# Graph attention layer, gated edge-MLP message layer, both with normalisation

A Trainium2 kernel in raw Bass, and a series of changes to it. Each change is traced through the code, then its result is given.

Each engine runs its own instruction stream, and explicit semaphores order every hand-over between them. The first phase projects 49 node blocks into `T` and `hi_d`, then takes the edges in 70 groups of up to three 512-edge quads: the tensor engine forms sums, logits and aggregates, the vector engine does the leaky maximum, the segment scans and the additions into `acc`, and the scalar engine copies out of PSUM and takes exponentials. A middle loop of seven turns divides by the softmax sums, adds `x`, normalises and writes `y_d`. A second edge loop of 208 quads in four rotating slots computes gated edge messages and aggregates them, and a last loop of seven turns applies the output weights, normalises and stores `out`.

## The inputs

The reference program's inputs, by name, type and shape:

~~~text
x: float32 [6250, 128]
src: int32 [106250]
dst: int32 [106250]
edge_attr_64: float32 [106250, 64]
edge_weight: float32 [106250]
L0_gnn_w1: float32 [128, 128]
L0_gnn_w2: float32 [128, 128]
L0_gnn_a: float32 [1, 128]
L1_gnn_We1: float32 [64, 128]
L1_gnn_be1: float32 [128]
L1_gnn_We2: float32 [128, 128]
L1_gnn_be2: float32 [128]
L1_gnn_Wt: float32 [1, 128]
L1_gnn_bt: float32 [128]
L1_gnn_Wn1: float32 [256, 128]
L1_gnn_bn1: float32 [128]
L1_gnn_Wn2: float32 [128, 128]
L1_gnn_bn2: float32 [128]
~~~

## The kernel

This version passes the check below. Parts that the changes do not touch are left out, as marked.

~~~python
from contextlib import ExitStack
import concourse.bass as bass
from concourse import mybir
ALU = mybir.AluOpType
ACT = mybir.ActivationFunctionType
F32 = mybir.dt.float32
BF16 = mybir.dt.bfloat16
I32 = mybir.dt.int32
P = 128
C = 128
NODES = 6250
EDGES = 106250
HEADS = 8
HC = C // HEADS
EC = 64
NB = -(-NODES // P)
NCH = 7
NC = NB // NCH
QE = 512
NQ = -(-EDGES // QE)
QP = NQ // 2
TAIL = EDGES - (NQ - 1) * QE
GQ, GT = 3, 12
NG = -(-NQ // GQ)
LASTQ = NQ - (NG - 1) * GQ
W = 64
NP = 6400
HALO = 2
BT = GT + 2 * HALO
LT_TILES = (NG - 1) * GT + BT
NO_NODE = 30000
BIG = float(2 ** 100)
EPS = 1e-5
RB = 4
assert NCH * NC == NB and 2 * QP == NQ and NQ % RB == 0
def is_int(v):
    return isinstance(v, int)
def need(eng, sem, value):
    if is_int(value) and value <= 0:
        return
    eng.wait_ge(sem, value)
def build(nc, x, src, dst, attr, ew, w1, w2, a, We1, be1, We2, be2, Wt, bt, Wn1, bn1, Wn2, bn2,
          hi_d, y_d, rel_d, scan_d, out):
    with ExitStack() as ctx:
        def sb(name, shape, dt=F32):
            return ctx.enter_context(nc.sbuf_tensor(name, shape, dt))
        def sem(name):
            return ctx.enter_context(nc.semaphore(name))
        T = sb("T", [P, 2 * NB, 3, C], BF16)
        acc = sb("acc", [P, 2, NP])
        L = sb("L", [P, 3, BT * HEADS])
        G = sb("G", [P, 3, GT * C])
# ... lines 53 to 56 left out
        V = sb("V", [P, GQ, QE])
        E = sb("E", [P, GQ, QE])
        Dsc = sb("Dsc", [BT, 3, P + 1])
        X16 = sb("X16", [BT, P])
        XH = sb("XH", [HEADS, P])
# ... lines 62 to 66 left out
        XM = sb("XM", [P, P])
        EXT = sb("EXT", [P, P])
        EXs = sb("EXs", [P, GT * HEADS])
        R64 = sb("R64", [P, NQ * 4])
        IDX = sb("IDX", [P, NQ * 4], I32)
# ... lines 72 to 96 left out
        TF = T[:, :, :, :].rearrange("p b k c -> p (b k c)").bitcast(F32)
# ... lines 98 to 105 left out
        DR = V[0:QP, 0:2, :]
        DS = oh2[0:QP, 0:2 * QE].rearrange("p (k e) -> p k e", k=2)
# ... lines 108 to 116 left out
        CW = NCH * C
# ... lines 118 to 138 left out
        ps = [ctx.enter_context(nc.psum_tensor(f"ps{i}", [P, 512], F32)) for i in range(8)]
        s_w = sem("weights_loaded")
        s_col = sem("columns_loaded")
        s_x = sem("x_loaded")
        s_fill = sem("fills_done")
        s_e = sem("edge_lists_loaded")
        s_row = sem("base_row_loaded")
# ... lines 146 to 152 left out
        s_hh = sem("projections_ready")
        s_hic = sem("hi_copied")
        s_h1 = sem("hj_first_parts")
        s_hr = sem("hj_remainders")
# ... lines 157 to 172 left out
        s_log = sem("logits_ready")
        s_lc = sem("logits_copied")
        s_lt = sem("logits_transposed")
        s_lx = sem("links_spread")
        s_mask = sem("links_ready")
        s_r1 = sem("first_scan_done")
        s_sh1 = sem("carry_down_ready")
# ... lines 180 to 182 left out
        s_r4 = sem("fourth_scan_done")
        s_xm = sem("max_subtracted")
        s_exp = sem("exponentials_ready")
        s_ext = sem("exponentials_transposed")
        s_exs = sem("exponentials_copied")
        s_oh = sem("window_onehots_ready")
        s_msg = sem("messages_ready")
        s_agg = sem("aggregates_ready")
        s_acc = sem("aggregates_added")
        s_m = {n: sem("mid_" + n) for n in ("dx", "den", "rec", "gat", "gT", "xs", "st", "mv", "ve", "sd", "rs", "x1",
                                            "xT", "xTc", "x1c", "y", "ys", "cl")}
        s_mx = sem("mid_x_loaded")
        s_mr = sem("mid_last_rows_loaded")
# ... lines 196 to 199 left out
        s_b = {n: sem("edge_" + n) for n in ("at", "atc", "h1", "r1", "ef", "tw", "efs", "z", "zs", "h", "oh",
                                             "agg", "acc", "idx", "cl")}
        s_f = {n: sem("last_" + n) for n in ("ac", "o", "xs", "st", "mv", "ve", "sd", "rs", "x2")}
        s_out = sem("output_written")
        s_passed = {n: sem("waits_passed_" + n) for n in ("sp", "pool", "pe", "dve")}
        ctx.enter_context(nc.allow_non_contiguous_dma(reason="a few hundred words in all"))
        block = ctx.enter_context(nc.Block())
        def pair_of(pair, part, blocks):
            flat = T[:, :, :, :].rearrange("p b k c -> p b (k c)")
            if is_int(pair):
                return flat[:, 4 * pair:4 * pair + 2 * blocks:2, part * C:(part + 1) * C]
            return flat[:, bass.ds(4 * pair, blocks, 2), part * C:(part + 1) * C]
        def passed(eng, name):
            eng.sem_inc(s_passed[name], 1)
        def quads(g):
            return LASTQ if is_int(g) and g == NG - 1 else GQ
        def run_steps(eng, step):
            for g in range(3):
                step(g, g % 3, g // 3)
            turns = (NG - 1 - 3) // 3 - 1
            with_loop = 3 + 3 * turns
            with eng.Fori(0, turns) as k:
                for i in range(3):
                    step(3 * k + 3 + i, i, k + 1)
            for g in range(with_loop, NG + 2):
                step(g, g % 3, g // 3)
        def stage(g, lag):
            if is_int(g):
                return g - lag if 0 <= g - lag < NG else None
            return g - lag
        def later(q, lag):
            if is_int(q):
                return q - lag if 0 <= q - lag < NQ else None
            return q - lag
        def slot(r, k, lag):
            d = r - lag
            return d % RB, k + d // RB
        def run_edges(eng, edge):
            for q in range(RB):
                edge(q, q, 0)
            with eng.Fori(1, NQ // RB - 1) as k:
                for r in range(RB):
                    edge(k * RB + r, r, k)
            for q in range(NQ - RB, NQ + 4):
                edge(q, q % RB, q // RB)
        @block.sync
        def _(sp):
            sp.dma_start(W12[:, 0:C], w1).then_inc(s_w, 16)
            sp.dma_start(W12[:, C:2 * C], w2).then_inc(s_w, 16)
            FB = NB - 1
            for c in range(NC):
                b1 = min((c + 1) * NCH, FB)
                sp.dma_start(xN[:, c * NCH:b1, :],
                             x[c * NCH * P:b1 * P, :].rearrange("(b p) c -> p b c", p=P)).then_inc(s_x, 16)
            sp.wait_ge(s_fill, 9)
            sp.dma_start(xN[0:NODES - FB * P, FB, :], x[FB * P:NODES, :]).then_inc(s_x, 16)
            for lst, t in ((dst, D4i), (src, S4i)):
                sp.dma_start(t[:, 0, :], lst[0:QP * QE].rearrange("(p e) -> p e", e=QE)).then_inc(s_e, 16)
                sp.dma_start(t[0:QP - 1, 1, :],
                             lst[QP * QE:(NQ - 1) * QE].rearrange("(p e) -> p e", e=QE)).then_inc(s_e, 16)
                sp.dma_start(t[QP - 1:QP, 1, 0:TAIL],
                             lst[(NQ - 1) * QE:EDGES].rearrange("(p e) -> p e", p=1)).then_inc(s_e, 16)
            sp.dma_start(P4i[0:1, 0, 1:QE], dst[0:QE - 1].rearrange("(p e) -> p e", p=1)).then_inc(s_e, 16)
            sp.dma_start(P4i[1:QP, 0, :],
# ... lines 264 to 288 left out
            with sp.Fori(0, NB // 8) as k:
                for r in range(4):
                    sp.wait_ge(s_hic, 4 * k + r + 1)
                    sp.dma_start(hi_d[bass.ds((k * 8 + r * 2) * P, 2 * P), :].rearrange("(b p) c -> p b c", p=P),
                                 hiS[:, r, :, :]).then_inc(s_hw[r], 16)
            sp.wait_ge(s_hic, NB // 2 + 1)
            sp.dma_start(hi_d[(NB - 1) * P:NB * P, :], hiS[:, 0, 0, :]).then_inc(s_hw[0], 16)
            sp.wait_ge(s_h3, NB // 2 + 1)
# ... lines 297 to 299 left out
            def step(g, s, n):
                f = stage(g, 0)
                if f is not None:
                    need(sp, s_ohT, GQ * (f - 2))
                    cnt = quads(f) * QE
                    sp.dma_start(Dbc[:, s, 0:cnt],
                                 rel_d[bass.ds(f * (GQ * QE), cnt)].rearrange("(o e) -> o e", o=1)
                                 .to_broadcast([P, cnt])).then_inc(s_db[s], 16)
                    need(sp, s_lx, f - 2)
                    passed(sp, "sp")
                    sp.dma_start(Dsc[:, s, :], bass.AP(scan_d.tensor, f * (GT * P), [[P, BT], [1, P + 1]])
                                 ).then_inc(s_ds[s], 16)
            run_steps(sp, step)
            sp.wait_ge(s_acc, 2 * NQ)
            with sp.Fori(0, NC - 1) as c:
                sp.wait_ge(s_m["xs"], c)
                sp.dma_start(xc, x[bass.ds(c * CW, CW), :].rearrange("(b p) c -> p b c", p=P)).then_inc(s_mx, 16)
                sp.wait_ge(s_m["ys"], c + 1)
                sp.dma_start(y_d[bass.ds(c * CW, CW), :].rearrange("(b p) c -> p b c", p=P), yS).then_inc(s_yw, 16)
            r0 = (NC - 1) * CW
            sp.wait_ge(s_m["xs"], NC - 1)
            sp.dma_start(xc[0:NODES - FB * P, NCH - 1, :], x[FB * P:NODES, :]).then_inc(s_mr, 16)
            sp.wait_ge(s_mr, 16)
            sp.dma_start(xc[:, 0:NCH - 1, :],
                         x[r0:FB * P, :].rearrange("(b p) c -> p b c", p=P)).then_inc(s_mx, 16)
            sp.wait_ge(s_m["ys"], NC)
            sp.dma_start(y_d[r0:NB * P, :].rearrange("(b p) c -> p b c", p=P), yS).then_inc(s_yw, 16)
            def load(q, r, last=False):
# ... lines 328 to 336 left out
                e0 = q * QE
                sp.wait_ge(s_b["cl"], 1)
                sp.dma_start(atB[:, r, 0:full * EC].rearrange("p (t c) -> p t c", c=EC),
                             attr[e0:e0 + full * P, :].rearrange("(t p) c -> p t c", p=P)).then_inc(s_at[r], 16)
# ... lines 341 to 351 left out
            with sp.Fori(0, NC - 1) as c:
                sp.wait_ge(s_f["x2"], c + 1)
                sp.dma_start(out[bass.ds(c * CW, CW), :].rearrange("(b p) c -> p b c", p=P), yS).then_inc(s_out, 16)
            sp.wait_ge(s_f["x2"], NC)
            sp.dma_start(out[r0:FB * P, :].rearrange("(b p) c -> p b c", p=P), yS[:, 0:NCH - 1, :]).then_inc(s_out, 16)
            sp.dma_start(out[FB * P:NODES, :], yS[0:NODES - FB * P, NCH - 1, :]).then_inc(s_out, 16)
# ... lines 358 to 390 left out
            def step(g, s, n):
                f = stage(g, 0)
                if f is None:
                    return
                pool.wait_ge(s_idx, f + 1)
                need(pool, s_msg, f - 2)
                passed(pool, "pool")
                for t in range(quads(f) * 4):
                    pool.indirect_dma_start(
                        out=G[:, s, t * C:(t + 1) * C], out_offset=None, in_=hi_d[:, :],
                        in_offset=bass.IndirectOffsetOnAxis(ap=idx[:, s, t:t + 1], axis=0)).then_inc(s_g[s], 16)
            run_steps(pool, step)
            pool.wait_ge(s_yw, 16 * NC)
            def gather_y(q, r):
                pool.wait_ge(s_b["idx"], q + 1)
                need(pool, s_b["zs"], q - RB + 1)
                passed(pool, "pool")
                for t in range(4):
                    pool.indirect_dma_start(
                        out=Yb[:, r, t * C:(t + 1) * C], out_offset=None, in_=y_d[:, :],
                        in_offset=bass.IndirectOffsetOnAxis(ap=idx[:, r, t:t + 1], axis=0)).then_inc(s_gy[r], 16)
# ... lines 412 to 416 left out
        U = ps[0:3]
# ... lines 418 to 420 left out
        def _(act):
            for c in range(NC):
                act.wait_ge(s_xt, c + 1)
                for i, w_ in ((0, 4), (1, 3)):
                    act.activation(xT[:, c * CW + i * 512:c * CW + i * 512 + w_ * P], ps[i][:, 0:w_ * P],
                                   ACT.Copy).then_inc(s_xtc, 1)
            def second_part(pair, r, blocks=2):
                act.wait_ge(s_hr, pair + 1)
                act.activation(pair_of(pair, 1, blocks), hjr[:, r, 0:blocks, :], ACT.Copy).then_inc(s_h2, 1)
            def first_parts(pair, r, k, blocks=2):
                act.wait_ge(s_hh, pair + 1)
                need(act, s_hw[r], 16 * k)
                src_ = ps[2 + r][:, 0:blocks * 2 * C].rearrange("p (b h c) -> p b h c", b=blocks, h=2)
                act.activation(hiS[:, r, 0:blocks, :], src_[:, :, 0, :], ACT.Copy).then_inc(s_hic, 1)
                act.activation(pair_of(pair, 0, blocks), src_[:, :, 1, :], ACT.Copy).then_inc(s_h1, 1)
            for r in range(4):
                first_parts(r, r, 0)
# ... lines 438 to 446 left out
            def stage_idx(f, s):
                cnt = quads(f) * 4
                act.activation(idx[:, s, 0:cnt], IDX[:, bass.ds(f * GT, cnt)], ACT.Copy).then_inc(s_idx, 1)
# ... lines 450 to 452 left out
            def step(g, s, n):
                f, b = stage(g, 0), stage(g, 1)
                nq = quads(f) if f is not None else 0
                def scaled(j):
                    act.wait_ge(s_u, f * GQ + j + 1)
                    need(act, s_lk, (f - 1) * GQ + j + 1)
                    act.activation(V[:, j, :], U[j][:, :], ACT.Copy, scale=0.3).then_inc(s_v, 1)
                def keep(j):
                    act.wait_ge(s_log, f * GQ + j + 1)
                    logit = Lp[:, j * 32:(j + 1) * 32]
                    half = HALO * HEADS
                    if j == 0 and (not is_int(f) or f):
                        act.activation(L[:, (s - 1) % 3, BT * HEADS - half:BT * HEADS], logit[:, 0:half], ACT.Copy)
                    if j == GQ - 1:
                        act.activation(L[:, (s + 1) % 3, 0:half], logit[:, half:2 * half], ACT.Copy)
                    act.activation(L[:, s, half + j * 32:half + (j + 1) * 32], logit, ACT.Copy).then_inc(s_lc, 1)
                def links():
                    if b is None:
                        return
                    act.wait_ge(s_lx, b + 1)
                    need(act, s_r4, b)
                    act.activation(link[:, :], LTp[:, P:2 * P + 1], ACT.Copy, scale=BIG).then_inc(s_mask, 1)
                for j in range(nq):
                    scaled(j)
                    if j == 1:
                        keep(0)
                        links()
                        if not is_int(f) or f + 3 < NG:
                            stage_idx(f + 3, s)
                if nq <= 1:
                    if nq:
                        keep(0)
                    links()
                for j in range(1, nq):
                    keep(j)
                if b is not None:
                    act.wait_ge(s_xm, b + 1)
                    need(act, s_ext, b)
                    act.activation(EXT[:, :], XM[:, :], ACT.Exp).then_inc(s_exp, 1)
                    act.wait_ge(s_ext, b + 1)
                    need(act, s_agg, GQ * b)
                    act.activation(EXs[:, :], EXp[:, HALO * HEADS:(HALO + GT) * HEADS], ACT.Copy).then_inc(s_exs, 1)
            run_steps(act, step)
            with act.Fori(0, NC) as c:
# ... lines 497 to 503 left out
            def stage_b(q, r):
                act.activation(idx[:, r, 0:4], IDX[:, bass.ds(q * 4, 4)], ACT.Copy).then_inc(s_b["idx"], 1)
            for q in range(RB):
                stage_b(q, q)
            def edge(q, r, k):
                z, e, h = later(q, 3), later(q, 2), later(q, 1)
                if z is not None:
                    act.wait_ge(s_b["zs"], z + 1)
                    need(act, s_b["agg"], z)
                    act.activation(hS, zS, ACT.Relu).then_inc(s_b["h"], 1)
                    if not is_int(z) or z + RB < NQ:
                        stage_b(z + RB, (r - 3) % RB)
                if e is not None:
                    rr, kk = slot(r, k, 2)
                    act.wait_ge(s_ew[rr], 16 * (kk + 1))
                    need(act, s_b["efs"], e)
                    act.activation(twS, ewB[:, rr, :], ACT.Sigmoid, bias=cols[:, 4:5],
                                   scale=cols[:, 3:4]).then_inc(s_b["tw"], 1)
                if h is not None:
                    act.wait_ge(s_b["h1"], h + 1)
                    need(act, s_b["ef"], h)
                    act.activation(r1S, ps[1][:, :], ACT.Relu, bias=cols[:, 1:2]).then_inc(s_b["r1"], 1)
            run_edges(act, edge)
            act.wait_ge(s_b["acc"], 2 * NQ)
            with act.Fori(0, NC) as c:
                act.wait_ge(s_f["o"], c)
                act.activation(gat, accH[:, bass.ds(c * CW, CW)], ACT.Copy).then_inc(s_f["ac"], 1)
                act.activation(rec[0:1, :], accN[:, bass.ds(c * CW, CW)], ACT.Copy).then_inc(s_f["ac"], 1)
                act.wait_ge(s_f["ve"], c + 1)
                act.activation(sd[:, :], ve[:, :], ACT.Sqrt).then_inc(s_f["sd"], 1)
        @block.vector
        def _(dve):
            steps = [0]
            def settled(ins):
                steps[0] += 1
                ins.then_inc(s_own, 1)
                dve.wait_ge(s_own, steps[0])
            dve.memset(xN[:, NB - 1, :], 0.0).then_inc(s_fill, 1)
            settled(dve.memset(P4i[:, :, :], NO_NODE))
            dve.memset(D4i[:, 1, :], NO_NODE).then_inc(s_fill, 1)
            dve.memset(S4i[:, 1, :], 0).then_inc(s_fill, 1)
            dve.memset(P4i[0:1, 0, 0:1], -1).then_inc(s_fill, 1)
            dve.memset(T[W:P, 2 * NB - 1, :, :], 0.0).then_inc(s_fill, 1)
            dve.memset(front[:, :], -1.0).then_inc(s_fill, 1)
            dve.memset(back[:, :], -1.0).then_inc(s_fill, 1)
            dve.memset(xT[:, NB * C:NP], 0.0).then_inc(s_fill, 1)
            dve.memset(L[:, :, :], 0.0).then_inc(s_fill, 1)
            dve.wait_ge(s_c, 6)
            dve.wait_ge(s_c2, 9)
# ... lines 553 to 568 left out
            for i in range(16):
# ... lines 570 to 572 left out
                dve.tensor_copy(to, ps[6 + i % 2][:, 0:QP]).then_inc(s_etc, 1)
            def remainder(pair, r, blocks=2):
                dve.wait_ge(s_h1, pair + 1)
                hj = ps[2 + r][:, 0:blocks * 2 * C].rearrange("p (b h c) -> p b h c", b=blocks, h=2)[:, :, 1, :]
                dve.tensor_tensor(hjr[:, r, 0:blocks, :], hj, pair_of(pair, 0, blocks),
                                  ALU.subtract).then_inc(s_hr, 1)
            def third_part(pair, r, blocks=2):
                dve.wait_ge(s_h2, pair + 1)
                dve.tensor_tensor(pair_of(pair, 2, blocks), hjr[:, r, 0:blocks, :], pair_of(pair, 1, blocks),
                                  ALU.subtract).then_inc(s_h3, 1)
            for r in range(4):
# ... lines 584 to 597 left out
            def block_onehot(f, s, n, j):
                if j == 0:
                    dve.wait_ge(s_db[s], 16 * (n + 1))
                need(dve, s_u, (f - 1) * GQ + j + 1)
                dve.tensor_scalar(ohT[:, j, :], Dbc[:, s, j * QE:(j + 1) * QE], pF[:, 0:1], None,
                                  ALU.is_equal).then_inc(s_ohT, 1)
            for j in range(GQ):
                block_onehot(0, 0, 0, j)
            def step(g, s, n):
# ... lines 607 to 609 left out
                def leaky(j):
                    if j >= nq:
                        return
                    dve.wait_ge(s_v, f * GQ + j + 1)
                    need(dve, s_log, (f - 1) * GQ + j + 1)
                    dve.tensor_tensor(E[:, j, :], U[j][:, :], V[:, j, :], ALU.max).then_inc(s_lk, 1)
                def add(j):
                    if p is None or j >= quads(p):
                        return
                    dve.wait_ge(s_agg, p * GQ + j + 1)
                    need(dve, s_acc, 2 * (p * GQ + j))
                    base = dve.value_load(baseR[0:1, bass.ds(p * GQ + j, 1)], min_val=0, max_val=NODES - 1)
                    w_ = acc[:, 0, bass.ds(base, W)]
                    dve.tensor_tensor(w_, AG[:, j * P:j * P + W], w_, ALU.add).then_inc(s_acc, 1)
                    w_ = accD[:, bass.ds(base, W)]
                    dve.tensor_tensor(w_, AG[0:HEADS, j * P + W:(j + 1) * P], w_, ALU.add).then_inc(s_acc, 1)
                def nxt(j):
                    if j < nxq:
                        block_onehot(nx, (s + 1) % 3, n + (s + 1) // 3, j)
# ... lines 629 to 634 left out
                if b is not None:
                    bs = (s - 1) % 3
                    dve.wait_ge(s_mask, b + 1)
                    dve.wait_ge(s_lt, b + 1)
                    dve.tensor_tensor_scan(R1[:, :], link[:, 0:P], LTp[:, 0:P], -1e30, ALU.add,
# ... lines 640 to 650 left out
                if b is not None:
                    need(dve, s_agg, GQ * b)
                    cnt = quads(b) * 4
                    dve.tensor_tensor(oh[:, 0:cnt * W].rearrange("p (t n) -> p t n", n=W),
                                      iotaF[:, :].unsqueeze(1).to_broadcast([P, cnt, W]),
                                      R64[:, bass.ds(b * GT, cnt)].unsqueeze(2).to_broadcast([P, cnt, W]),
                                      ALU.is_equal).then_inc(s_oh, 1)
                    dve.wait_ge(s_sh2, b + 1)
                    dve.tensor_tensor_scan(R4[:, ::-1], link[:, P:0:-1], R2[:, ::-1], shp[:, 1:2], ALU.add,
                                           ALU.max).then_inc(s_r4, 1)
                    dve.wait_ge(s_r4, b + 1)
                    need(dve, s_exp, b)
                    dve.tensor_tensor(XM[:, :], LTp[:, 0:P], R4[:, :], ALU.subtract).then_inc(s_xm, 1)
                    dve.wait_ge(s_exs, b + 1)
                    ex = EXp[:, HALO * HEADS:(HALO + cnt) * HEADS]
                    dve.tensor_tensor(msg[:, 0:cnt * C].rearrange("p (a c) -> p a c", c=HC),
                                      ex.unsqueeze(2).to_broadcast([P, cnt * HEADS, HC]),
                                      G[:, bs, 0:cnt * C].rearrange("p (a c) -> p a c", c=HC),
                                      ALU.mult).then_inc(s_msg, 1)
            run_steps(dve, step)
            def normalise(c, S, src_x, dst_x, row_ready):
                for i in range(NCH):
                    ins = dve.bn_stats(st[:, i, :], src_x[:, i, :])
# ... lines 674 to 680 left out
                dve.tensor_scalar(ve[:, :], mv[:, :, 1], EPS, None, ALU.add).then_inc(S["ve"], 1)
                dve.wait_ge(S["sd"], c + 1)
                dve.reciprocal(rs[:, :], sd[:, :]).then_inc(S["rs"], 1)
                dve.wait_ge(S["rs"], c + 1)
                for i in range(NCH):
                    ins = dve.tensor_scalar(dst_x(i), src_x[:, i, :], mv[:, i, 0:1], rs[:, i:i + 1],
                                            ALU.subtract, ALU.mult)
                ins.then_inc(row_ready, 1)
            dve.wait_ge(s_acc, 2 * NQ)
            with dve.Fori(0, NC) as c:
                dve.wait_ge(s_m["dx"], c + 1)
                dve.tensor_scalar(rec[:, 0:512], ps[6][:, :], 1e-30, None, ALU.max)
                dve.tensor_scalar(rec[:, 512:CW], ps[7][:, 0:CW - 512], 1e-30, None, ALU.max).then_inc(s_m["den"], 1)
                dve.wait_ge(s_m["den"], c + 1)
                dve.reciprocal(rec, rec).then_inc(s_m["rec"], 1)
                dve.wait_ge(s_m["rec"], c + 1)
                dve.tensor_tensor(gat, acc[:, 0, bass.ds(c * CW, CW)], rec, ALU.mult).then_inc(s_m["gat"], 1)
                dve.wait_ge(s_m["gT"], c + 1)
                dve.wait_ge(s_mx, 16 * (c + 1))
                dve.tensor_tensor(xs[:, 0:4, :], ps[0][:, :].rearrange("p (b c) -> p b c", b=4), xc[:, 0:4, :], ALU.add)
                dve.tensor_tensor(xs[:, 4:NCH, :], ps[1][:, 0:CW - 512].rearrange("p (b c) -> p b c", b=3),
                                  xc[:, 4:NCH, :], ALU.add).then_inc(s_m["xs"], 1)
                dve.wait_ge(s_m["xs"], c + 1)
                dve.wait_ge(s_m["x1c"], c)
                normalise(c, s_m, xs, lambda i: x1S[:, i, :], s_m["x1"])
                dve.wait_ge(s_m["y"], c + 1)
                dve.wait_ge(s_yw, 16 * c)
                for i, (bk, w_) in enumerate(((4, 4), (5, 3))):
                    ins = dve.tensor_tensor(yS[:, 4 * i:4 * i + w_, :],
                                            ps[bk][:, 0:w_ * C].rearrange("p (b c) -> p b c", b=w_),
                                            bn1B[:, :].unsqueeze(1).to_broadcast([P, w_, C]), ALU.add)
                ins.then_inc(s_m["ys"], 1)
            dve.memset(acc[:, :, :], 0.0).then_inc(s_m["cl"], 1)
            dve.wait_ge(s_m["cl"], 1)
            def edge(q, r, k):
                g4, z, e = later(q, 4), later(q, 3), later(q, 2)
                t = later(q, 0)
                if g4 is not None:
                    dve.wait_ge(s_b["agg"], g4 + 1)
                    need(dve, s_b["acc"], 2 * g4)
                    base = dve.value_load(baseR[0:1, bass.ds(g4, 1)], min_val=0, max_val=NODES - 1)
                    w_ = accH[:, bass.ds(base, W)]
                    dve.tensor_tensor(w_, ps[4][:, 0:W], w_, ALU.add).then_inc(s_b["acc"], 1)
                    w_ = accN[:, bass.ds(base, W)]
                    dve.tensor_tensor(w_, ps[4][0:1, W:2 * W], w_, ALU.add).then_inc(s_b["acc"], 1)
                if z is not None:
                    rr, kk = slot(r, k, 3)
                    dve.wait_ge(s_gy[rr], 64 * (kk + 1))
                    dve.wait_ge(s_b["z"], z + 1)
                    need(dve, s_b["h"], z)
                    dve.tensor_tensor(zS, ps[3][:, :], Yb[:, rr, :], ALU.add).then_inc(s_b["zs"], 1)
                    need(dve, s_b["agg"], z)
                    dve.tensor_tensor(ohB.rearrange("p (t n) -> p t n", n=W),
                                      iotaF[:, :].unsqueeze(1).to_broadcast([P, 4, W]),
                                      R64[:, bass.ds(z * 4, 4)].unsqueeze(2).to_broadcast([P, 4, W]),
                                      ALU.is_equal).then_inc(s_b["oh"], 1)
                if e is not None:
                    dve.wait_ge(s_b["ef"], e + 1)
                    dve.wait_ge(s_b["tw"], e + 1)
                    need(dve, s_b["z"], e)
                    dve.scalar_tensor_tensor(out=efS, in0=ps[2][:, :], scalar=cols[:, 2:3], in1=twS,
                                             op0=ALU.add, op1=ALU.mult).then_inc(s_b["efs"], 1)
                if t is not None:
                    dve.wait_ge(s_b["at"], t + 1)
                    need(dve, s_b["h1"], t)
                    dve.tensor_copy(atS, ps[0][0:EC, :]).then_inc(s_b["atc"], 1)
                if is_int(q) and q == NQ - 2:
                    dve.wait_ge(s_b["tw"], NQ - RB)
                    dve.memset(atB[:, RB - 1, :], 0.0)
                    dve.memset(ewB[:, RB - 1, :], 0.0).then_inc(s_b["cl"], 1)
            run_edges(dve, edge)
            dve.wait_ge(s_b["acc"], 2 * NQ)
            with dve.Fori(0, NC) as c:
                dve.wait_ge(s_f["x2"], c)
                dve.wait_ge(s_f["o"], c + 1)
                for i, (bk, w_) in enumerate(((0, 4), (1, 3))):
                    ins = dve.scalar_tensor_tensor(
                        out=xs[:, 4 * i:4 * i + w_, :].rearrange("p b c -> p (b c)"),
                        in0=X1[:, bass.ds(c * CW + i * 512, w_ * C)], scalar=2.0,
                        in1=ps[bk][:, 0:w_ * C], op0=ALU.mult, op1=ALU.add)
                ins.then_inc(s_f["xs"], 1)
                dve.wait_ge(s_f["xs"], c + 1)
                dve.wait_ge(s_out, 16 * c)
                normalise(c, s_f, xs, lambda i: yS[:, i, :], s_f["x2"])
        @block.tensor
        def _(pe):
# ... lines 767 to 772 left out
                                       ident[:, :])
                ins.then_inc(s_xt, 1)
            pe.wait_ge(s_p, 1)
            for i in range(16):
                lst, k, j = i // 8, i // 4 % 2, i % 4
                need(pe, s_etc, i - 1)
                pe.transpose(ps[6 + i % 2][:, 0:QP], (DR, S4)[lst][:, k, j * P:(j + 1) * P],
                             ident[0:QP, 0:QP]).then_inc(s_et, 1)
            pe.wait_ge(s_xtc, 2 * NC)
            pe.wait_ge(s_fill, 9)
            pe.wait_ge(s_w, 32)
            for b in range(NB):
                pair, r = b // 2, b // 2 % 4
                if b % 2 == 0:
                    need(pe, s_hr, pair - 3)
                c0 = b % 2 * 2 * C
                ins = pe.matmul(ps[2 + r][:, c0:c0 + 2 * C], xT[:, b * C:(b + 1) * C], W12[:, :],
                                start=True, stop=True)
                if b % 2 == 1 or b == NB - 1:
                    ins.then_inc(s_hh, 1)
            pe.wait_ge(s_hr, NB // 2 + 1)
            def step(g, s, n):
                f, b, p = stage(g, 0), stage(g, 1), stage(g, 2)
                nq = quads(f) if f is not None else 0
                def sums(j):
                    if j >= nq:
                        return
                    if j == 0:
                        pe.wait_ge(s_g[s], 192 * n + 64 * nq)
                    q = f * GQ + j
                    pe.wait_ge(s_ohT, q + 1)
                    need(pe, s_lk, (f - 1) * GQ + j + 1)
                    col = pe.value_load(tabR[0:1, bass.ds(q, 1)], min_val=0, max_val=(2 * NB - 1) * 3 * C)
                    for part in range(3):
                        pe.matmul(U[j][:, :], flatT[:, bass.ds(col + part * C, C)], ohT[:, j, :],
                                  start=(part == 0), stop=False)
                    for i in range(4):
                        t = 4 * j + i
                        ins = pe.matmul(U[j][:, i * P:(i + 1) * P], G[:, s, t * C:(t + 1) * C], ident[:, :],
                                        start=False, stop=(i == 3))
                    ins.then_inc(s_u, 1)
                def logits(j):
                    if j >= nq:
                        return
                    pe.wait_ge(s_lk, f * GQ + j + 1)
                    need(pe, s_lc, f * GQ + j)
                    for i in range(4):
                        c0 = j * 32 + i * HEADS
                        ins = pe.matmul(Lp[:, c0:c0 + HEADS], E[:, j, i * P:(i + 1) * P], Aw[:, :],
                                        start=True, stop=True)
                    ins.then_inc(s_log, 1)
                def aggregate(j):
                    if p is None or j >= quads(p):
                        return
                    if j == 0:
                        pe.wait_ge(s_oh, p + 1)
                        pe.wait_ge(s_msg, p + 1)
                        pe.wait_ge(s_exs, p + 1)
                    need(pe, s_acc, 2 * (p * GQ + j))
                    for i in range(4):
                        t = 4 * j + i
                        pe.matmul(AG[:, j * P:j * P + W], msg[:, t * C:(t + 1) * C], oh[:, t * W:(t + 1) * W],
                                  start=(i == 0), stop=(i == 3))
                    for i in range(4):
                        t = 4 * j + i
                        ins = pe.matmul(AG[0:HEADS, j * P + W:(j + 1) * P], EXs[:, t * HEADS:(t + 1) * HEADS],
                                        oh[:, t * W:(t + 1) * W], start=(i == 0), stop=(i == 3))
                    ins.then_inc(s_agg, 1)
                sums(0)
                aggregate(0)
                sums(1)
                if b is not None:
                    bs, bn_ = (s - 1) % 3, n + (s - 1) // 3
                    pe.wait_ge(s_ds[bs], 16 * (bn_ + 1))
                    need(pe, s_xm, b)
                    pe.matmul(LTp[:, P:2 * P + 1], X16[:, :], Dsc[:, bs, :], start=True, stop=True).then_inc(s_lx, 1)
                logits(0)
                aggregate(1)
                sums(2)
                if b is not None:
                    last = is_int(b) and b == NG - 1
                    pe.wait_ge(s_lc, NQ if last else (b + 1) * GQ + 1)
                    pe.wait_ge(s_mask, b + 1)
                    pe.transpose(LTp[:, 0:P], L[:, (s - 1) % 3, :], ident[:, :]).then_inc(s_lt, 1)
                logits(1)
                aggregate(2)
                if b is not None:
                    pe.wait_ge(s_r1, b + 1)
                    need(pe, s_r4, b)
                    pe.matmul(shp[:, 0:1], down[:, :], R1[:, P - 1:P], start=True, stop=True).then_inc(s_sh1, 1)
                logits(2)
                if b is not None:
# ... lines 865 to 867 left out
                    need(pe, s_msg, b)
                    need(pe, s_exs, b)
                    pe.transpose(EXp[:, 0:P], EXT[:, :], ident[:, :]).then_inc(s_ext, 1)
            pe.wait_ge(s_tab, 1)
            pe.wait_ge(s_odd, 32)
            flatT = T[:, :, :, :].rearrange("p b k c -> p (b k c)")
            run_steps(pe, step)
            pe.wait_ge(s_acc, 2 * NQ)
            with pe.Fori(0, NC) as c:
                pe.wait_ge(s_m["den"], c)
                pe.matmul(ps[6][:, :], XH[:, :], accD[:, bass.ds(c * CW, 512)], start=True, stop=True)
                pe.matmul(ps[7][:, 0:CW - 512], XH[:, :], accD[:, bass.ds(c * CW + 512, CW - 512)],
                          start=True, stop=True).then_inc(s_m["dx"], 1)
                pe.wait_ge(s_m["gat"], c + 1)
                pe.wait_ge(s_m["xs"], c)
                for i in range(NCH):
                    ins = pe.transpose(ps[i // 4][:, (i % 4) * P:(i % 4 + 1) * P], gat[:, i * C:(i + 1) * C],
                                       ident[:, :])
                ins.then_inc(s_m["gT"], 1)
                pe.wait_ge(s_m["x1"], c + 1)
                for i in range(NCH):
                    ins = pe.transpose(ps[2 + i // 4][:, (i % 4) * P:(i % 4 + 1) * P],
                                       x1S[:, i, :], ident[:, :])
                ins.then_inc(s_m["xT"], 1)
                pe.wait_ge(s_m["xTc"], 2 * c + 2)
                pe.wait_ge(s_m["ys"], c)
                for i in range(NCH):
                    ins = pe.matmul(ps[4 + i // 4][:, (i % 4) * P:(i % 4 + 1) * P], x1T[:, i * C:(i + 1) * C],
                                    wN1[:, 0, :], start=True, stop=True)
                ins.then_inc(s_m["y"], 1)
            def edge(q, r, k):
                g4, z, e, h, t = (later(q, lag) for lag in (4, 3, 2, 1, 0))
                if g4 is not None:
                    pe.wait_ge(s_b["h"], g4 + 1)
                    pe.wait_ge(s_b["oh"], g4 + 1)
                    need(pe, s_b["acc"], 2 * g4)
                    for i in range(4):
                        pe.matmul(ps[4][:, 0:W], hS[:, i * C:(i + 1) * C], ohB[:, i * W:(i + 1) * W],
                                  start=(i == 0), stop=(i == 3))
                    for i in range(4):
                        ins = pe.matmul(ps[4][0:1, W:2 * W], ones[:, 0:1], ohB[:, i * W:(i + 1) * W],
                                        start=(i == 0), stop=(i == 3))
                    ins.then_inc(s_b["agg"], 1)
                if z is not None:
                    pe.wait_ge(s_b["efs"], z + 1)
                    need(pe, s_b["zs"], z)
                    for i in range(4):
                        ins = pe.matmul(ps[3][:, i * C:(i + 1) * C], efS[:, i * P:(i + 1) * P], wN1[:, 1, :],
                                        start=True, stop=True)
                    ins.then_inc(s_b["z"], 1)
                if e is not None:
                    pe.wait_ge(s_b["r1"], e + 1)
                    need(pe, s_b["efs"], e)
                    pe.matmul(ps[2][:, :], wE2[:, :], r1S, start=True, stop=True).then_inc(s_b["ef"], 1)
                if h is not None:
                    pe.wait_ge(s_b["atc"], h + 1)
                    need(pe, s_b["r1"], h)
                    pe.matmul(ps[1][:, :], wE1[:, :], atS, start=True, stop=True).then_inc(s_b["h1"], 1)
                if t is not None:
                    last = is_int(t) and t == NQ - 1
                    pe.wait_ge(s_at[r], 16 * (k + 1) + 16 * last)
                    need(pe, s_b["atc"], t)
                    passed(pe, "pe")
                    for i in range(4):
                        ins = pe.transpose(ps[0][0:EC, i * P:(i + 1) * P], atB[:, r, i * EC:(i + 1) * EC],
                                           ident[:, :])
                    ins.then_inc(s_b["at"], 1)
            run_edges(pe, edge)
            pe.wait_ge(s_b["acc"], 2 * NQ)
            with pe.Fori(0, NC) as c:
                pe.wait_ge(s_f["ac"], 2 * c + 2)
                pe.wait_ge(s_f["xs"], c)
                for i in range(NCH):
                    o = ps[i // 4][:, (i % 4) * P:(i % 4 + 1) * P]
                    pe.matmul(o, gat[:, i * C:(i + 1) * C], wN2[:, :], start=True, stop=False)
                    ins = pe.matmul(o, rec[0:1, i * C:(i + 1) * C], bn2R[:, :], start=False, stop=True)
                ins.then_inc(s_f["o"], 1)
_INS = ["x", "src", "dst", "edge_attr_64", "edge_weight", "L0_gnn_w1", "L0_gnn_w2", "L0_gnn_a", "L1_gnn_We1",
        "L1_gnn_be1", "L1_gnn_We2", "L1_gnn_be2", "L1_gnn_Wt", "L1_gnn_bt", "L1_gnn_Wn1", "L1_gnn_bn1",
        "L1_gnn_Wn2", "L1_gnn_bn2"]
def kernel(**inputs):
# ... lines 949 to 953 left out
    for name in _INS:
        v = np.ascontiguousarray(inputs[name])
        arrays[f"in_{name}"] = v
        args.append(nc.dram_tensor(f"in_{name}", v.shape, mybir.dt.from_np(v.dtype), kind="ExternalInput").ap())
    hi_d = nc.dram_tensor("hi_rows", (NB * P, C), F32, kind="Internal").ap()
    y_d = nc.dram_tensor("y_rows", (NB * P, C), F32, kind="Internal").ap()
    rel_d = nc.dram_tensor("block_destinations", (NQ * QE,), BF16, kind="Internal").ap()
    scan_d = nc.dram_tensor("scan_destinations", (HALO * P + NQ * QE + 16 * P,), F32, kind="Internal").ap()
    out = nc.dram_tensor("out", (NODES, C), F32, kind="ExternalOutput").ap()
# ... lines 963 to 966 left out
~~~

## The check

Each version is built for the chip and then run in the instruction-level simulator with its race detector on. The run must end, and the outputs must be finite and agree with the reference within bounds. A version can fail by a data race (a PSUM bank conflict among them), a semaphore race, a deadlock, NaN or inf, wrong values, a read of memory that it has not written, or a refusal by the build. The simulator fills memory that was never written with NaN and refuses most reads of bytes that still belong to an earlier tile.

## Change 1, to the kernel above

~~~diff
--- before.py
+++ after.py
@@ -779,12 +779,13 @@
                 pe.transpose(ps[6 + i % 2][:, 0:QP], (DR, S4)[lst][:, k, j * P:(j + 1) * P],
                              ident[0:QP, 0:QP]).then_inc(s_et, 1)
             pe.wait_ge(s_xtc, 2 * NC)
-            pe.wait_ge(s_fill, 9)
+            pe.wait_ge(s_fill, 5)
             pe.wait_ge(s_w, 32)
             for b in range(NB):
                 pair, r = b // 2, b // 2 % 4
                 if b % 2 == 0:
                     need(pe, s_hr, pair - 3)
+                    need(pe, s_hic, pair - 3)
                 c0 = b % 2 * 2 * C
                 ins = pe.matmul(ps[2 + r][:, c0:c0 + 2 * C], xT[:, b * C:(b + 1) * C], W12[:, :],
                                 start=True, stop=True)
~~~

The tensor engine now waits for `s_fill` at 5 instead of 9 before the projections, and each pair also waits for `s_hic` at `pair - 3`. Two things are to be checked: whether every later fill the tensor engine depends on, such as those of `xT` and `L`, is ordered before its use, and whether each `s_hic` count can be reached before the matmuls that wait for it.

The nine `s_fill` increments come in this order: `xN`, `D4i`, `S4i`, the first element of `P4i`, the block of `T`, `front`, `back`, `xT[:, NB * C:NP]`, `L`. A count of 5 covers the block of `T`. The projections read `xT[:, b * C:(b + 1) * C]` for `b` up to 48, columns 0 to 6271; the eighth fill writes 6272 to 6399. Everything after that loop stands behind `pe.wait_ge(s_hr, NB // 2 + 1)`. The subtract in `remainder` raises `s_hr` and is issued after all nine memsets; the Trainium skill's PSUM page calls the vector and scalar queues strict FIFOs whose increments fire on completion. The transpose of `L`, and `keep`, which waits for `s_log`, both follow the ninth fill.

`need(pe, s_hic, pair - 3)` first emits a wait at pair 4, for 1. In `first_parts` the scalar engine raises `s_hic` one activation before `s_h1`, and `remainder` waits for `s_h1` before it raises `s_hr`. The wait on `s_hr` one line earlier therefore already implies the same `s_hic` count, up to 21 at pair 24.

Verdict: it passes the check.

Result: the version passed the check.

## Change 2, to the kernel above

~~~diff
--- before.py
+++ after.py
@@ -751,7 +751,6 @@
             run_edges(dve, edge)
             dve.wait_ge(s_b["acc"], 2 * NQ)
             with dve.Fori(0, NC) as c:
-                dve.wait_ge(s_f["x2"], c)
                 dve.wait_ge(s_f["o"], c + 1)
                 for i, (bk, w_) in enumerate(((0, 4), (1, 3))):
                     ins = dve.scalar_tensor_tensor(
~~~

The vector engine's last loop no longer waits for `s_f["x2"]` at `c` before it waits for `s_f["o"]` and writes `xs`. Two things are to be checked: whether each turn's writes to `xs` are ordered after the previous `normalise` has read it, and whether `st`, `mv`, `ve` and `rs` are rewritten only after the previous turn's reads of them.

`normalise` ends with seven `tensor_scalar` instructions that read `xs[:, i, :]`; only the last raises `s_f["x2"]`. The next turn writes `xs` after `dve.wait_ge(s_f["o"], c + 1)` alone. Take `c = 1`. `s_f["o"]` at 2 needs `s_f["ac"]` at 4 and `s_f["xs"]` at 1 on the tensor engine. The scalar engine copies for `ac` in its second turn after waiting for `s_f["ve"]` at 1 in its first. That reaches back to the `ve` instruction of turn 0. The vector engine's own wait on `S["rs"]` adds the reciprocal. The seven reads come after both, and nothing before the write to `xs[:, 0:4, :]` waits for them. The Trainium skill's VectorE page says that the gap between two operations of that engine is no data-visibility fence, so queue position alone does not order the pair.

`st`, `mv`, `ve` and `rs` are rewritten inside `normalise`, behind `dve.wait_ge(s_out, 16 * c)`. The store that brings `s_out` to 16 waits for `s_f["x2"]` at 1, so these hold. The write to `xs` stands above that line and races with the reads.

Verdict: it fails with a data race.

Result: the version failed with a data race.

~~~text
RaceCondition: Single-core race (core 0)
WRITE(T) without proper synchronization with prior op READ(T) which is DVE instruction #2900, but this WRITE is only synchronized with DVE instructions through #2899.
Prior Instruction I-3558 : DVE TensorScalarPtr wait:S[last_rs]>=R[DVE_tmp_3516] out=[dt.float32@T_set+10752:[[18816, 128], [1, 128]]] in=[dt.float32@T_set+8960:[[18816, 128], [1, 128]], dt.float32@mv_set:[[14, 128], [1, 1]], dt.float32@rs_set:[[7, 128], [1, 1]]] op0=AluOpType.subtract reverse0=False op1=AluOpType.mult reverse1=False apply_transpose=False is_tensor_scalar_addr=False is_scalar_tensor_tensor=False is_tensor_tensor_scan=False negate_second_output=False 
[cut]
~~~

## Change 3, to the kernel above

~~~diff
--- before.py
+++ after.py
@@ -844,7 +844,7 @@
                 if b is not None:
                     bs, bn_ = (s - 1) % 3, n + (s - 1) // 3
                     pe.wait_ge(s_ds[bs], 16 * (bn_ + 1))
-                    need(pe, s_xm, b)
+                    need(pe, s_mask, b)
                     pe.matmul(LTp[:, P:2 * P + 1], X16[:, :], Dsc[:, bs, :], start=True, stop=True).then_inc(s_lx, 1)
                 logits(0)
                 aggregate(1)
@@ -852,7 +852,7 @@
                 if b is not None:
                     last = is_int(b) and b == NG - 1
                     pe.wait_ge(s_lc, NQ if last else (b + 1) * GQ + 1)
-                    pe.wait_ge(s_mask, b + 1)
+                    need(pe, s_xm, b)
                     pe.transpose(LTp[:, 0:P], L[:, (s - 1) % 3, :], ident[:, :]).then_inc(s_lt, 1)
                 logits(1)
                 aggregate(2)
~~~

The tensor engine's matmul into `LTp[:, P:2 * P + 1]` now waits for `s_mask` at `b` instead of `s_xm`, and its transpose into `LTp[:, 0:P]` waits for `s_xm` at `b` instead of `s_mask` at `b + 1`. Two things are to be checked: whether that matmul is ordered after the vector engine's reads of `LTp`, and whether that transpose is ordered after the scalar engine's read for `link`.

At group `b` of 1 or more, the matmul into `LTp[:, P:2 * P + 1]` follows `aggregate(0)` in the same step. That call has `p = b - 1` and waits for `s_exs` at `p + 1`, which is `b`. The scalar engine raises `s_exs` for a group only after its own `act.wait_ge(s_xm, b + 1)` for that group, so the subtract for `XM` is finished. The scan into `R1` is covered by the tensor engine's wait on `s_r1` one step earlier. The matmul is ordered after the vector engine's reads.

At `b = 0` the matmul raises `s_lx` to 1, and `links()` then reads `LTp[:, P:2 * P + 1]`. The transpose now has `need(pe, s_xm, 0)`, which emits nothing, and `s_lc` at (0 + 1) * 3 + 1 = 4. Group 0 gives three of these counts; the fourth comes from `keep(0)` of group 1. In the scalar engine's step `links()` stands right after that `keep(0)`.

The wait therefore stops one activation before the read for `link`. The transpose writes columns 0 to 127 while that read may be on columns 128 to 256 of the same bank and partitions: a bank race.

Verdict: it fails with a data race.

Result: the version failed with a data race.

~~~text
PsumBankConflict: PSUM bank conflict (core 0): PE WRITE(ps4) and the earlier Activation READ(ps4) both use PSUM bank 4, partitions 0-31, and nothing orders them: the earlier instruction is Activation instruction #105 and engine PE is only synchronized with Activation instructions through #104. Two engines may not access one 2048-byte PSUM bank within the same 32-partition quadrant at the same time, reads included and whether or not their bytes overlap (here partitions 0-127 on Activation and 0-127 on PE): the bank is one single-ported RAM per partition and the hardware does not arbitrate. On trn2 the NEFF runs to completion and NRT reports TRAINIUM_NC_ERROR_TYPE_PSUM_COLLISION (NRT_EXEC_COMPLETED_WITH_ERR, code 1004), a colliding read can return corrupted data and a colliding Activation or DVE write is mostly dropped; measured for every pairing of a PE write, an Activation read or write and a DVE read or write in one block, clean across quadrants and across banks. Order the two with a semaphore wait, or put them on different banks. (neuron-cc's scheduler fences such pairs, in a pass concourse does not run; Tile serializes the accesses to each PSUM bank.)
[cut]
~~~
